# Rework of the kernel's tail: last batch's sum, final copies and final stores spread over more engines

A Trainium2 kernel in raw Bass, reviewed for correctness before it was run.

## The reference

~~~python
import numpy as np
import jax
import jax.numpy as jnp
def _softmax(x, axis=-1):
    return jax.nn.softmax(x, axis=axis)
def _gelu(x):
    return jax.nn.gelu(x, approximate=True)
def _silu(x):
    return jax.nn.silu(x)
def _sigmoid(x):
    return jax.nn.sigmoid(x)
def _layernorm(x, axis=-1, eps=1e-05):
    m = jnp.mean(x, axis=axis, keepdims=True)
    v = jnp.var(x, axis=axis, keepdims=True)
    return (x - m) / jnp.sqrt(v + eps)
def _scatter_add(tgt, idx, src, axis=0):
    return tgt.at[idx].add(src)
def _segment_sum(src, seg, n):
    return jax.ops.segment_sum(src, seg, n)
kernel_name = 'mk_cond_resid_d2_seqx_r8_de8ce0'
def setup_inputs(seed: int=0):
    np.random.seed(seed)
    _w = jnp.asarray
    def _rec_inputs():
        import jax
        import jax.numpy as jnp
        _rk = jax.random.key(seed)
        x = -0.0005207 + 1.001 * jax.random.normal(jax.random.fold_in(_rk, 1), (16, 128, 128), jnp.float32)
        _lenS = 128 - jax.random.randint(jax.random.fold_in(_rk, 7), (16,), 0, max(1, 128 // 4) + 1, jnp.int32)
        _lenS2 = 128 - jax.random.randint(jax.random.fold_in(_rk, 8), (16,), 0, max(1, 128 // 4) + 1, jnp.int32)
        fside_Bx8_0 = jax.random.uniform(jax.random.fold_in(_rk, 11), (16, 8), jnp.float32, 0.0, 0.556406)
        condB_sharedgateprob = jax.random.uniform(jax.random.fold_in(_rk, 12), (16,), jnp.float32, 0.0, 0.794948)
        itok_B_1_98 = jax.random.randint(jax.random.fold_in(_rk, 13), (16,), 1, 99, jnp.int32)
        return (x, fside_Bx8_0, condB_sharedgateprob, itok_B_1_98)
    x, fside_Bx8_0, condB_sharedgateprob, itok_B_1_98 = _rec_inputs()
    def _L0_cond_setup():
        import jax, jax.numpy as jnp
        import numpy as np
        E, B, S, D, F = (8, 2, 128, 128, 512)
        key = jax.random.key(seed)
        ks = jax.random.split(key, 9)
        sc_d = 1.0 / np.sqrt(D)
        sc_f = 1.0 / np.sqrt(F)
        hidden_states = jax.random.normal(ks[0], (B, S, D), dtype=jnp.float32)
        gating_probs = jax.nn.softmax(jax.random.normal(ks[1], (B, E), dtype=jnp.float32), axis=-1)
        shared_gate_prob = jax.nn.sigmoid(jax.random.normal(ks[2], (B, 1), dtype=jnp.float32))
        Wg = jax.random.normal(ks[3], (E, D, F), dtype=jnp.float32) * sc_d
        Wu = jax.random.normal(ks[4], (E, D, F), dtype=jnp.float32) * sc_d
        Wd = jax.random.normal(ks[5], (E, F, D), dtype=jnp.float32) * sc_f
        Sg = jax.random.normal(ks[6], (D, F), dtype=jnp.float32) * sc_d
        Su = jax.random.normal(ks[7], (D, F), dtype=jnp.float32) * sc_d
        Sd = jax.random.normal(ks[8], (F, D), dtype=jnp.float32) * sc_f
        return {'hidden_states': hidden_states, 'gating_probs': gating_probs, 'shared_gate_prob': shared_gate_prob, 'Wg': Wg, 'Wu': Wu, 'Wd': Wd, 'Sg': Sg, 'Su': Su, 'Sd': Sd}
    _L0_cond_all = _L0_cond_setup()
    _L0_cond_in = {k: v for k, v in _L0_cond_all.items() if k in ('Wg', 'Wu', 'Wd', 'Sg', 'Su', 'Sd')}
    del _L0_cond_all
    def _L1_cond_setup():
        import jax, jax.numpy as jnp
        import numpy as np
        B = 128
        D = 128
        K = 100
        key = jax.random.key(seed)
        kx, kt, ks = jax.random.split(key, 3)
        x = jax.random.normal(kx, (B, D, D), dtype=jnp.float32)
        T = jax.random.normal(kt, (K, D, D), dtype=jnp.float32)
        fwd_steps = jax.random.randint(ks, (B,), 1, K + 1, dtype=jnp.int64)
        return {'x': x, 'fwd_steps': fwd_steps, 'T': T}
    _L1_cond_all = _L1_cond_setup()
    _L1_cond_in = {k: v for k, v in _L1_cond_all.items() if k in ('T',)}
    del _L1_cond_all
    return {'x': x, 'fside_Bx8_0': fside_Bx8_0, 'condB_sharedgateprob': condB_sharedgateprob, 'itok_B_1_98': itok_B_1_98, 'L0_cond_Wg': _L0_cond_in['Wg'], 'L0_cond_Wu': _L0_cond_in['Wu'], 'L0_cond_Wd': _L0_cond_in['Wd'], 'L0_cond_Sg': _L0_cond_in['Sg'], 'L0_cond_Su': _L0_cond_in['Su'], 'L0_cond_Sd': _L0_cond_in['Sd'], 'L1_cond_T': _L1_cond_in['T']}
def reference(x, fside_Bx8_0, condB_sharedgateprob, itok_B_1_98, L0_cond_Wg, L0_cond_Wu, L0_cond_Wd, L0_cond_Sg, L0_cond_Su, L0_cond_Sd, L1_cond_T):
    import jax
    import jax.numpy as jnp
    def _L0_cond_ref(hidden_states, gating_probs, shared_gate_prob, Wg, Wu, Wd, Sg, Su, Sd):
        import jax, jax.numpy as jnp
        import numpy as np
        E, B, S, D, F = (8, 2, 128, 128, 512)
        h = hidden_states
        g = jnp.einsum('bsd,edf->ebsf', h, Wg)
        u = jnp.einsum('bsd,edf->ebsf', h, Wu)
        expert_outs = jnp.einsum('ebsf,efd->ebsd', jax.nn.silu(g) * u, Wd)
        expert_output = jnp.einsum('be,ebsd->bsd', gating_probs, expert_outs)
        shared = jnp.einsum('bsf,fd->bsd', jax.nn.silu(h @ Sg) * (h @ Su), Sd)
        sg = shared_gate_prob[:, :, None]
        return (1.0 - sg) * expert_output + sg * shared
    def _L1_cond_ref(x, fwd_steps, T):
        import jax, jax.numpy as jnp
        import numpy as np
        B = 128
        D = 128
        K = 100
        Tb = T[fwd_steps - 1]
        return jnp.einsum('bij,bjk->bik', Tb, x)
    x = x + _L0_cond_ref(x, fside_Bx8_0, condB_sharedgateprob[:, None], L0_cond_Wg, L0_cond_Wu, L0_cond_Wd, L0_cond_Sg, L0_cond_Su, L0_cond_Sd)
    x = x + _L1_cond_ref(x, itok_B_1_98, L1_cond_T)
    return x
_drawn_inputs = setup_inputs
def setup_inputs(seed=0):
    import zlib
    import numpy as np
    out = dict(_drawn_inputs(seed))
    spreads = {}
    factors = {}
    for name, (base, spread) in spreads.items():
        noise = np.random.default_rng([zlib.crc32(name.encode()), seed]).standard_normal(out[name].shape)
        drawn = base * np.exp(spread * noise) if base else spread * noise
        out[name] = jnp.asarray(drawn.astype(out[name].dtype))
    for name, factor in factors.items():
        out[name] = (out[name] * factor).astype(out[name].dtype)
    return out
~~~

## The kernel before

This version passed the check below.

~~~python
from contextlib import ExitStack
import concourse.bass as bass
from concourse import mybir
P = 128
F32 = mybir.dt.float32
F32R = mybir.dt.float32r
ALU = mybir.AluOpType
ACT = mybir.ActivationFunctionType
def moe_then_step_kernel(
    nc: bass.Bass,
    xT: bass.AP,
    side: bass.AP,
    step: bass.AP,
    W_gu0: bass.AP,
    W_gu1: bass.AP,
    W_gu: bass.AP,
    W_d0: bass.AP,
    W_all: bass.AP,
    TT: bass.AP,
    z: bass.AP,
    out: bass.AP,
):
    S, B, D = out.shape
    E = W_all.shape[0]
    NC = W_all.shape[2]
    K = TT.shape[0]
    assert S == P and D == P
    BT = 4
    NT = B // BT
    W = BT * S
    U = NT * NC
    N_LOOP = (E - 2) * U
    LATE = N_LOOP + U
    N = LATE + 2 * U
    HR = 4
    LAG = 2
    PEEL_ACT = 6
    PEEL_DVE = 5
    EARLY = 3
    assert NC == 4 and NT == 4 and E % 2 == 0
    groups = [(E - 2, t) for t in range(NT)]
    groups += [(E - 1, t) for t in range(NT - 1)] + [(E, t) for t in range(NT - 1)]
    groups += [(E - 1, NT - 1), (E, NT - 1)]
    def place(k):
        return k // U % 2, k % U // NC, k % NC
    def late_place(n):
        e, t = groups[(n - N_LOOP) // NC]
        return e % 2, t, n % NC
    with ExitStack() as ctx:
        def sb(name, shape, dt=F32):
            return ctx.enter_context(nc.sbuf_tensor(name, shape, dt))
        def sem(name):
            return ctx.enter_context(nc.semaphore(name))
        zero = sb("zero", [P, P])
        x_hi = sb("x_hi", [P, NT, W], F32R)
        x_lo = sb("x_lo", [P, NT, W], F32R)
        w_raw = sb("w_raw", [P, 2, NC, 3, P])
        w_hi = sb("w_hi", [P, 2, NC, 3, P], F32R)
        w_lo = sb("w_lo", [P, 2, NC, 3, P], F32R)
        silu_g = sb("silu_g", [P, 2, W])
        h_hi = sb("h_hi", [P, HR, W], F32R)
        h_lo = sb("h_lo", [P, HR, W], F32R)
        scaled = sb("scaled", [P, 2, W])
        acc = sb("acc", [P, NT, W])
        yT = sb("yT", [P, NT, W])
        yB = sb("yB", [P, NT - 1, W])
        y = sb("y", [P, B, D])
        res = sb("res", [P, B, D])
        T_plus = sb("T_plus", [P, B, P])
        ident = sb("ident", [P, P])
        side_b = sb("side_b", [P, (E + 1) * B])
        rest_b = sb("rest_b", [P, B])
        coef = sb("coef", [P, (E + 1) * B])
        silu_0 = sb("silu_0", [P, 1])
        g_bank = [ctx.enter_context(nc.psum_tensor(f"g_bank{i}", [P, W], F32)) for i in range(2)]
        u_bank = [ctx.enter_context(nc.psum_tensor(f"u_bank{i}", [P, W], F32)) for i in range(HR)]
        o_bank = [ctx.enter_context(nc.psum_tensor(f"o_bank{i}", [P, W], F32)) for i in range(2)]
        x_in = [sem(f"x_in{i}") for i in range(3)]
        wc0_in = [sem(f"wc0_in{i}") for i in range(3)]
        wd0_in = sem("wd0_in")
        w_in = [sem(f"w_in{s}") for s in range(2)]
        c_in = sem("c_in")
        T_in = sem("T_in")
        yB_done = sem("yB_done")
        z_out = sem("z_out")
        y_in = [sem(f"y_in{t}") for t in range(NT - 1)]
        late_done = sem("late_done")
        zero_done = sem("zero_done")
        ident_done = sem("ident_done")
        coef_step = sem("coef_step")
        x_rounded = sem("x_rounded")
        w0_rounded = sem("w0_rounded")
        w_rounded = sem("w_rounded")
        w_ready = sem("w_ready")
        g_done = sem("g_done")
        g_read = sem("g_read")
        u_done = sem("u_done")
        h_done = sem("h_done")
        h_rounded = sem("h_rounded")
        split_done = sem("split_done")
        o_done = sem("o_done")
        scaled_done = sem("scaled_done")
        acc_done = sem("acc_done")
        T_done = sem("T_done")
        yT_done = sem("yT_done")
        y_turned = sem("y_turned")
        y_done = sem("y_done")
        r_done = sem("r_done")
        res_done = sem("res_done")
        stored = sem("stored")
        parts = [(t * BT, BT) for t in range(NT - 1)] + [((NT - 1) * BT + b, 1) for b in range(BT)]
        last_part = len(parts) - 1
        parts_of = [[i for i, (b, _) in enumerate(parts) if b // BT == t] for t in range(NT)]
        def part_bank(i):
            b, nb = parts[i]
            return [o_bank[0], g_bank[0], o_bank[0]][i] if nb == BT else u_bank[b % BT]
        MOVED = NT - 1
        SUM = [LATE + NC * (NT + t) + LAG for t in range(MOVED)]
        SUM_BANK = [o_bank[(len(groups) - 1 - d) % 2] for d in (4, 3, 2, 0)]
        SCALE_LAST = LATE + 2 * U - LAG
        STEP_0 = LATE + 24
        COPY_0 = LATE + 25
        Q = 32
        block = ctx.enter_context(nc.Block())
        @block.sync
        def _(sp):
            def load_expert(slot, e):
                sp.dma_start(w_raw[:, slot, :, :, :], W_all[e, :, :, :, :].rearrange("a p c m f -> (a p) c m f")).then_inc(w_in[slot], 16)
            def load_x(t0, t1, s):
                sp.dma_start(acc[:, t0:t1, :], xT[t0:t1, :, :].rearrange("t p w -> p t w")).then_inc(s, 16)
            load_x(0, 1, x_in[0])
            sp.dma_start(w_raw[:, 0, 0, 0:2, :], W_gu0[:, :, :]).then_inc(wc0_in[0], 16)
            sp.dma_start(w_raw[:, 0, 1, 0:2, :], W_gu1[:, :, :]).then_inc(wc0_in[1], 16)
            sp.dma_start(w_raw[:, 0, 2:NC, 0:2, :], W_gu[:, :, :, :]).then_inc(wc0_in[2], 16)
            sp.dma_start(w_raw[:, 0, :, 2, :], W_d0[:, :, :]).then_inc(wd0_in, 16)
            load_x(1, 2, x_in[1])
            sp.dma_start(side_b[:, :], side).then_inc(c_in, 16)
            load_x(2, NT, x_in[2])
            load_expert(1, slice(0, 1))
            sp.wait_ge(split_done, EARLY)
            with sp.Fori(1, E // 2) as pair:
                for slot in range(2):
                    sp.wait_ge(w_ready, 2 * NC * pair + NC * (slot - 1))
                    load_expert(slot, bass.ds(2 * pair + slot - 1, 1))
            with sp.Fori(0, B) as b:
                which = sp.value_load(step[bass.ds(b, 1)].rearrange("(a n) -> a n", a=1), min_val=1, max_val=K)
                sp.dma_start(T_plus[:, bass.ds(b, 1), :], TT[bass.ds(which - 1, 1), :, :].rearrange("n j i -> j n i")).then_inc(T_in, 16)
            sp.wait_ge(w_ready, NC * (E - 1))
            load_expert(0, slice(E - 1, E))
            for t in range(MOVED):
                sp.wait_ge(yB_done, t + 1)
                sp.dma_start(z[t, :, :, :].rearrange("b p f -> p b f"),
                             yB[:, t, :].rearrange("p (b f) -> p b f", b=BT)).then_inc(z_out, 16)
                sp.wait_ge(z_out, 16 * (t + 1))
                for q in range(P // Q):
                    sp.dma_start(y[q * Q:(q + 1) * Q, t * BT:(t + 1) * BT, :].rearrange("p b (i c) -> p (b i) c", c=Q),
                                 z[t, :, :, q * Q:(q + 1) * Q].rearrange("b (i p) c -> p (b i) c", p=Q)).then_inc(y_in[t], 16)
            def store(first, last):
                b0, b1 = parts[first][0], parts[last][0] + parts[last][1]
                sp.dma_start(out[:, b0:b1, :], res[:, b0:b1, :]).then_inc(stored, 16)
            sp.wait_ge(res_done, 1)
            store(0, 0)
            sp.wait_ge(late_done, 1)
            store(1, 1)
            for first, last in [(NT - 2, NT - 2), (NT - 1, NT), (NT + 1, NT + 2)]:
                sp.wait_ge(res_done, last)
                store(first, last)
            sp.wait_ge(stored, 16 * (NT + 1))
        @block.gpsimd
        def _(pool):
            nc.gpsimd.memset(ident[:, :], 0.0).then_inc(ident_done, 1)
            pool.wait_ge(ident_done, 1)
            nc.gpsimd.affine_select(out=ident[:, :], in_=ident[:, :], compare_op=ALU.not_equal, fill=1.0, base=0,
                                    pattern=[[-1, P]], channel_multiplier=1).then_inc(ident_done, 1)
            def low_part(slot, c, m):
                return nc.gpsimd.tensor_tensor(w_lo[:, slot, c, m, :], w_raw[:, slot, c, m, :],
                                               w_hi[:, slot, c, m, :].bitcast(F32), ALU.subtract)
            def split_chunk(slot, c, count):
                nc.gpsimd.tensor_copy(w_hi[:, slot, c, :, :], w_raw[:, slot, c, :, :]).then_inc(w_rounded, 1)
                pool.wait_ge(w_rounded, count + 1)
                low_part(slot, c, slice(0, 3)).then_inc(w_ready, 1)
            pool.wait_ge(w0_rounded, 2)
            low_part(0, 0, slice(0, 2)).then_inc(w_ready, 1)
            pool.wait_ge(split_done, EARLY)
            low_part(0, 2, slice(0, 2)).then_inc(w_ready, 1)
            pool.wait_ge(w0_rounded, 4)
            low_part(0, slice(0, NC), 2).then_inc(w_ready, 1)
            low_part(0, 3, slice(0, 2)).then_inc(w_ready, 1)
            def split_x(t):
                pool.wait_ge(x_rounded, t + 1)
                nc.gpsimd.tensor_tensor(x_lo[:, t, :], acc[:, t, :], x_hi[:, t, :].bitcast(F32),
                                        ALU.subtract).then_inc(acc_done, 1)
            split_x(1)
            pool.wait_ge(c_in, 16)
            share_b = side_b[:, E * B:(E + 1) * B]
            nc.gpsimd.tensor_scalar(rest_b[:, :], share_b, -1.0, 1.0, ALU.mult, ALU.add).then_inc(coef_step, 1)
            nc.gpsimd.tensor_copy(coef[:, E * B:(E + 1) * B], share_b).then_inc(coef_step, 1)
            pool.wait_ge(coef_step, 2)
            nc.gpsimd.tensor_tensor(coef[:, 0:E * B].rearrange("p (e b) -> p e b", b=B),
                                    side_b[:, 0:E * B].rearrange("p (e b) -> p e b", b=B),
                                    rest_b[:, :].unsqueeze(1).to_broadcast([P, E, B]), ALU.mult).then_inc(coef_step, 1)
            for t in range(2, NT):
                split_x(t)
            def add_group(group, t):
                pool.wait_ge(acc_done, group + NT - 1)
                pool.wait_ge(scaled_done, group + 1)
                nc.gpsimd.tensor_tensor(acc[:, t, :], acc[:, t, :], scaled[:, t % 2, :], ALU.add).then_inc(acc_done, 1)
            def add_and_split(e, par, t):
                slot = (par + 1) % 2
                if t == 0:
                    pool.wait_ge(w_in[slot], 8 * e + 16)
                add_group(NT * (e + par) + t, t)
                if t < 2:
                    for c in (2 * t, 2 * t + 1):
                        split_chunk(slot, c, NC * (e + par) + c)
            with pool.Fori(0, E - 2, 2) as e:
                for par in range(2):
                    for t in range(NT):
                        add_and_split(e, par, t)
            for t in range(NT):
                add_and_split(E - 2, 0, t)
            for t in range(NT - 1):
                add_and_split(E - 2, 1, t)
            def add_unit(t):
                tile = slice(t * BT, (t + 1) * BT)
                nc.gpsimd.tensor_tensor(T_plus[:, tile, :], T_plus[:, tile, :],
                                        ident[:, :].unsqueeze(1).to_broadcast([P, BT, P]), ALU.add).then_inc(T_done, 1)
            pool.wait_ge(T_in, 16 * B)
            for t in range(NT):
                add_unit(t)
            add_group(E * NT - 1, NT - 1)
        @block.scalar
        def _(act):
            def silu(n, k):
                act.wait_ge(g_done, n + 1)
                nc.scalar.activation(silu_g[:, k % 2, :], g_bank[k % 2][:, :], ACT.Silu).then_inc(g_read, 1)
            def round_h(n, k):
                act.wait_ge(h_done, n + 1)
                nc.scalar.activation(h_hi[:, k % HR, :], u_bank[k % HR][:, :], ACT.Copy).then_inc(h_rounded, 1)
            def copy_y(i):
                b, nb = parts[i]
                act.wait_ge(y_turned, i - NT + 2)
                nc.scalar.activation(y[:, b:b + nb, :], part_bank(i)[:, 0:nb * D].rearrange("p (b d) -> p b d", b=nb),
                                     ACT.Copy).then_inc(y_done, 1)
            def round_x(t):
                act.wait_ge(x_in[min(t, 2)], 16)
                nc.scalar.activation(x_hi[:, t, :], acc[:, t, :], ACT.Copy).then_inc(x_rounded, 1)
            def round_w0(c, m):
                nc.scalar.activation(w_hi[:, 0, c, m, :], w_raw[:, 0, c, m, :], ACT.Copy).then_inc(w0_rounded, 1)
            act.wait_ge(zero_done, 1)
            nc.scalar.activation(silu_0[:, :], zero[:, 0:1], ACT.Silu)
            act.wait_ge(wc0_in[0], 16)
            for m in range(2):
                round_w0(0, m)
            act.wait_ge(wc0_in[1], 16)
            round_w0(1, slice(0, 2))
            silu(0, 0)
            act.wait_ge(wd0_in, 16)
            round_w0(slice(0, NC), 2)
            silu(1, 1)
            round_h(0, 0)
            round_x(1)
            for n in range(2, PEEL_ACT):
                silu(n, n)
                round_h(n - 1, n - 1)
                if n >= PEEL_ACT - 2:
                    round_x(NT - PEEL_ACT + n)
            with act.Fori(0, N - U, U) as n0:
                for k in range(PEEL_ACT, U + PEEL_ACT):
                    silu(n0 + k, k)
                    round_h(n0 + k - 1, k - 1)
            for n in range(N - U + PEEL_ACT, N + 1):
                if n < N:
                    silu(n, n)
                round_h(n - 1, n - 1)
            late = slice(BT, 2 * BT)
            act.wait_ge(r_done, 2)
            nc.scalar.activation(res[:, late, :], part_bank(1)[:, :].rearrange("p (b d) -> p b d", b=BT), ACT.Copy).then_inc(late_done, 1)
            for i in range(NT - 1, len(parts)):
                copy_y(i)
        @block.vector
        def _(dve):
            def make_h(n, k):
                dve.wait_ge(g_read, n + 1)
                dve.wait_ge(u_done, n + 1)
                nc.vector.tensor_tensor(u_bank[k % HR][:, :], u_bank[k % HR][:, :], silu_g[:, k % 2, :],
                                        ALU.mult).then_inc(h_done, 1)
            def split_h(n, k):
                dve.wait_ge(h_rounded, n + 1)
                nc.vector.tensor_tensor(h_lo[:, k % HR, :], u_bank[k % HR][:, :], h_hi[:, k % HR, :].bitcast(F32),
                                        ALU.subtract).then_inc(split_done, 1)
            def scale_group(m, t, done, bank):
                dve.wait_ge(o_done, done)
                dve.wait_ge(acc_done, m + NT - 2)
                nc.vector.tensor_tensor(scaled[:, t % 2, :].rearrange("p (b s) -> p b s", b=BT),
                                        bank[:, :].rearrange("p (b s) -> p b s", b=BT),
                                        coef[:, bass.ds(m * BT, BT)].unsqueeze(2).to_broadcast([P, BT, S]),
                                        ALU.mult).then_inc(scaled_done, 1)
            def add_shared(b):
                t, j = divmod(b, BT)
                s = slice(j * S, (j + 1) * S)
                nc.vector.scalar_tensor_tensor(out=yT[:, t, s], in0=SUM_BANK[t][:, s], scalar=coef[:, E * B + b:E * B + b + 1],
                                               in1=acc[:, t, s], op0=ALU.mult, op1=ALU.add).then_inc(yT_done, 1)
            def copy_result(i):
                b, nb = parts[i]
                dve.wait_ge(r_done, i + 1)
                nc.vector.tensor_copy(res[:, b:b + nb, :], part_bank(i)[:, 0:nb * D].rearrange("p (b d) -> p b d", b=nb))\
                    .then_inc(res_done, 1)
            nc.vector.memset(zero[:, :], 0.0).then_inc(zero_done, 1)
            dve.wait_ge(x_in[0], 16)
            nc.vector.tensor_copy(x_hi[:, 0, :], acc[:, 0, :]).then_inc(x_rounded, 1)
            dve.wait_ge(x_rounded, 1)
            nc.vector.tensor_tensor(x_lo[:, 0, :], acc[:, 0, :], x_hi[:, 0, :].bitcast(F32), ALU.subtract).then_inc(split_done, 1)
            dve.wait_ge(w0_rounded, 3)
            nc.vector.tensor_tensor(w_lo[:, 0, 1, 0:2, :], w_raw[:, 0, 1, 0:2, :], w_hi[:, 0, 1, 0:2, :].bitcast(F32),
                                    ALU.subtract).then_inc(split_done, 1)
            dve.wait_ge(wc0_in[2], 16)
            nc.vector.tensor_copy(w_hi[:, 0, 2:NC, 0:2, :], w_raw[:, 0, 2:NC, 0:2, :]).then_inc(split_done, 1)
            make_h(0, 0)
            make_h(1, 1)
            split_h(0, 0)
            for n in range(2, PEEL_DVE):
                make_h(n, n)
                split_h(n - 1, n - 1)
            with dve.Fori(0, (E - 1) * NT, NT) as m0:
                for k in range(PEEL_DVE, U + PEEL_DVE):
                    if k == NC + LAG:
                        dve.wait_ge(coef_step, 3)
                    if k in range(NC + LAG, U + PEEL_DVE, NC):
                        t = (k - NC - LAG) // NC
                        scale_group(m0 + t, t, m0 + t + 1, o_bank[t % 2])
                    make_h(m0 * NC + k, k)
                    split_h(m0 * NC + k - 1, k - 1)
            for n in range(LATE + PEEL_DVE, N + 1):
                if n in range(LATE + NC + LAG, SUM[0], NC):
                    t = (n - LATE - NC - LAG) // NC
                    scale_group((E - 1) * NT + t, t, (E - 1) * NT + t + 1, o_bank[t % 2])
                if n == SCALE_LAST:
                    scale_group(E * NT - 1, NT - 1, (E + 1) * NT - 1, o_bank[0])
                if n in SUM:
                    t = SUM.index(n)
                    dve.wait_ge(o_done, E * NT + t)
                    dve.wait_ge(acc_done, E * NT + t)
                    for j in range(BT):
                        add_shared(t * BT + j)
                if n - 1 in SUM:
                    t = SUM.index(n - 1)
                    dve.wait_ge(yT_done, BT * (t + 1))
                    nc.vector.transpose(yB[:, t, :], yT[:, t, :]).then_inc(yB_done, 1)
                if n == COPY_0:
                    copy_result(0)
                if n < N:
                    make_h(n, n)
                split_h(n - 1, n - 1)
            dve.wait_ge(o_done, (E + 1) * NT)
            dve.wait_ge(acc_done, NT - 1 + E * NT)
            for j in range(BT):
                add_shared((NT - 1) * BT + j)
            for i in range(NT - 2, len(parts)):
                copy_result(i)
        @block.tensor
        def _(pe):
            def product(bank, w, x_h, x_l, start, stop):
                nc.tensor.matmul(bank, w_hi[:, w[0], w[1], w[2], :], x_h, start=start, stop=False)
                nc.tensor.matmul(bank, w_hi[:, w[0], w[1], w[2], :], x_l, start=False, stop=False)
                return nc.tensor.matmul(bank, w_lo[:, w[0], w[1], w[2], :], x_h, start=False, stop=stop)
            def project_g(n, k, at):
                slot, t, c = at
                pe.wait_ge(g_read, n - 1)
                product(g_bank[k % 2][:, :], (slot, c, 0), x_hi[:, t, :], x_lo[:, t, :],
                        True, True).then_inc(g_done, 1)
            def project_u(n, k, at):
                slot, t, c = at
                if k >= LAG:
                    pe.wait_ge(split_done, EARLY + n + 1 - HR)
                product(u_bank[k % HR][:, :], (slot, c, 1), x_hi[:, t, :], x_lo[:, t, :],
                        True, True).then_inc(u_done, 1)
            def project_down(n, k, at):
                w = (at[0], at[2], 2)
                c, slot = k % NC, k % HR
                bank = o_bank[k // NC % 2]
                pe.wait_ge(h_rounded, n + 1)
                nc.tensor.matmul(bank[:, :], w_hi[:, w[0], w[1], w[2], :], h_hi[:, slot, :], start=c == 0, stop=False)
                nc.tensor.matmul(bank[:, :], w_lo[:, w[0], w[1], w[2], :], h_hi[:, slot, :], start=False, stop=False)
                pe.wait_ge(split_done, EARLY + n + 1)
                last = nc.tensor.matmul(bank[:, :], w_hi[:, w[0], w[1], w[2], :], h_lo[:, slot, :],
                                        start=False, stop=c == NC - 1)
                if c == NC - 1:
                    last.then_inc(o_done, 1)
            def turn_y(i):
                b, nb = parts[i]
                pe.wait_ge(yT_done, b + nb)
                for j in range(nb):
                    t, s = (b + j) // BT, ((b + j) % BT) * S
                    last = nc.tensor.transpose(part_bank(i)[:, j * D:(j + 1) * D], yT[:, t, s:s + S], ident[:, :])
                last.then_inc(y_turned, 1)
            def step_b(i, j):
                b, nb = parts[i]
                last = nc.tensor.matmul(part_bank(i)[:, j * D:(j + 1) * D], T_plus[:, b + j, :], y[:, b + j, :],
                                        start=True, stop=True)
                if j == nb - 1:
                    last.then_inc(r_done, 1)
            def wait_step(i):
                pe.wait_ge(T_done, parts[i][0] // BT + 1)
                if i < MOVED:
                    pe.wait_ge(y_in[i], 64)
                else:
                    pe.wait_ge(y_done, i - NT + 2)
            def step_y(i):
                wait_step(i)
                for j in range(parts[i][1]):
                    step_b(i, j)
            def warm_up(n):
                for _ in range(n):
                    nc.tensor.matmul(o_bank[1][:, 0:P], nought, nought, start=True, stop=True)
            nought = nc.const_aps.tensor(0.0, (P, P), F32)
            warm_up(8)
            def opening(x_part, w_part, start, stop):
                for bank, m in ((g_bank[0], 0), (u_bank[0], 1)):
                    last = nc.tensor.matmul(bank[:, :], w_part[:, 0, 0, m, :], x_part[:, 0, :], start=start, stop=stop)
                    if stop:
                        last.then_inc(u_done if m else g_done, 1)
            pe.wait_ge(x_rounded, 1)
            for bank, m in ((g_bank[0], 0), (u_bank[0], 1)):
                pe.wait_ge(w0_rounded, m + 1)
                nc.tensor.matmul(bank[:, :], w_hi[:, 0, 0, m, :], x_hi[:, 0, :], start=True, stop=False)
            pe.wait_ge(split_done, 1)
            opening(x_lo, w_hi, False, False)
            pe.wait_ge(w_ready, 1)
            opening(x_hi, w_lo, False, True)
            pe.wait_ge(w0_rounded, 3)
            nc.tensor.matmul(g_bank[1][:, :], w_hi[:, 0, 1, 0, :], x_hi[:, 0, :], start=True, stop=False)
            nc.tensor.matmul(g_bank[1][:, :], w_hi[:, 0, 1, 0, :], x_lo[:, 0, :], start=False, stop=False)
            pe.wait_ge(split_done, 2)
            nc.tensor.matmul(g_bank[1][:, :], w_lo[:, 0, 1, 0, :], x_hi[:, 0, :], start=False, stop=True).then_inc(g_done, 1)
            project_u(1, 1, place(1))
            with pe.Fori(0, E - 2, 2) as e:
                for k in range(LAG, 2 * U + LAG):
                    if k == LAG:
                        pe.wait_ge(w_ready, 2)
                    if k == LAG + 1:
                        pe.wait_ge(w_ready, NC)
                    if k % U == 0:
                        pe.wait_ge(w_ready, NC * (e + k // U + 1))
                    if k in range(NC, U, NC):
                        pe.wait_ge(acc_done, k // NC)
                    project_g(e * U + k, k, place(k))
                    project_u(e * U + k, k, place(k))
                    if k == LAG:
                        pe.wait_ge(w_ready, 3)
                    project_down(e * U + k - LAG, k - LAG, place(k - LAG))
            for n in range(N_LOOP + LAG, N):
                if n == LATE:
                    pe.wait_ge(w_ready, NC * E)
                if n in range(LATE + NC * (NT - 1), LATE + NC * NT):
                    pe.wait_ge(w_ready, NC * E + n % NC + 1)
                if n == STEP_0:
                    pe.wait_ge(yT_done, 2 * BT)
                    step_y(0)
                project_g(n, n, late_place(n))
                project_u(n, n, late_place(n))
                if n == STEP_0 + LAG:
                    pe.wait_ge(res_done, 1)
                if n == N - 1:
                    pe.wait_ge(yT_done, MOVED * BT)
                for d in {N - 2: [], N - 1: [N - 4, N - 3]}.get(n, [n - LAG]):
                    project_down(d, d, late_place(d))
            pe.wait_ge(g_read, N - 1)
            step_y(1)
            project_down(N - 2, N - 2, late_place(N - 2))
            project_down(N - 1, N - 1, late_place(N - 1))
            pe.wait_ge(scaled_done, E * NT)
            wait_step(MOVED - 1)
            step_b(MOVED - 1, 0)
            step_b(MOVED - 1, 1)
            turn_y(NT - 1)
            step_b(MOVED - 1, 2)
            turn_y(NT)
            step_b(MOVED - 1, 3)
            turn_y(NT + 1)
            turn_y(NT + 2)
            for j in range(BT):
                step_y(NT - 1 + j)
def kernel(**inputs):
    import numpy as _np
    import concourse.bacc as _bacc
    from concourse import mybir as _mybir
    from concourse.bass_utils import run_bass_kernel_spmd as _run
    P_, NC_ = 128, 4
    x = _np.asarray(inputs["x"])
    B_, S_, D_ = x.shape
    def pack(gate, up, down):
        e = gate.shape[0]
        g = gate.reshape(e, P_, NC_, P_)
        u = up.reshape(e, P_, NC_, P_)
        d = down.reshape(e, NC_, P_, P_).transpose(0, 2, 1, 3)
        return _np.stack([g, u, d], axis=3)
    routed = pack(*[_np.asarray(inputs[f"L0_cond_W{k}"]) for k in "gud"])
    shared = pack(*[_np.asarray(inputs[f"L0_cond_S{k}"])[None] for k in "gud"])
    side = _np.concatenate([_np.asarray(inputs["fside_Bx8_0"]).T.reshape(-1), _np.asarray(inputs["condB_sharedgateprob"])])
    laid = {
        "xT": x.transpose(2, 0, 1).reshape(D_, 4, -1).transpose(1, 0, 2),
        "side": _np.tile(side[None, :], (P_, 1)),
        "step": _np.asarray(inputs["itok_B_1_98"]),
        "W_gu0": routed[0, :, 0, 0:2],
        "W_gu1": routed[0, :, 1, 0:2],
        "W_gu": routed[0, :, 2:, 0:2],
        "W_d0": routed[0, :, :, 2],
        "W_all": _np.concatenate([routed[1:], shared], axis=0),
        "TT": _np.asarray(inputs["L1_cond_T"]).transpose(0, 2, 1),
    }
    nc = _bacc.Bacc("TRN2", target_bir_lowering=False, num_devices=1)
    arrays, args = {}, []
    for name in laid:
        a = _np.ascontiguousarray(laid[name])
        arrays[f"in_{name}"] = a
        args.append(nc.dram_tensor(f"in_{name}", a.shape, _mybir.dt.from_np(a.dtype), kind="ExternalInput").ap())
    args.append(nc.dram_tensor("turned_y", (3, 4, P_, P_), _mybir.dt.float32, kind="Internal").ap())
    args.append(nc.dram_tensor("out_y", (S_, B_, D_), _mybir.dt.float32, kind="ExternalOutput").ap())
    moe_then_step_kernel(nc, *args)
    r = _run(nc, [arrays], core_ids=[0])
    return _np.ascontiguousarray(_np.asarray(r.results[0]["out_y"]).transpose(1, 0, 2))
~~~

## The change

The change shortens the chain after the last expert group. The sum for batch 15 moves off the Vector engine: the Scalar engine multiplies its columns of the PSUM bank by the gate, and GpSimd adds the accumulator. The last four batches are then turned and stepped in the order 12, 13, 15, 14. Result copies are divided between Vector and Scalar, and the final store of two batches is issued from the Scalar queue.

~~~diff
--- before.py
+++ after.py
@@ -84,8 +84,10 @@
         yB_done = sem("yB_done")
         z_out = sem("z_out")
         y_in = [sem(f"y_in{t}") for t in range(NT - 1)]
         late_done = sem("late_done")
+        last_scaled = sem("last_scaled")
+        last_sum = sem("last_sum")
         zero_done = sem("zero_done")
         ident_done = sem("ident_done")
         coef_step = sem("coef_step")
         x_rounded = sem("x_rounded")
@@ -110,12 +112,16 @@
         stored = sem("stored")
         parts = [(t * BT, BT) for t in range(NT - 1)] + [((NT - 1) * BT + b, 1) for b in range(BT)]
         last_part = len(parts) - 1
         parts_of = [[i for i, (b, _) in enumerate(parts) if b // BT == t] for t in range(NT)]
+        def stepped(i):
+            return 1 + (i if i < NT - 1 else NT - 1 + IN_TURN.index(i))
         def part_bank(i):
             b, nb = parts[i]
             return [o_bank[0], g_bank[0], o_bank[0]][i] if nb == BT else u_bank[b % BT]
         MOVED = NT - 1
+        IN_TURN = [NT - 1, NT, NT + 2, NT + 1]
+        last_cols = slice((BT - 1) * S, BT * S)
         SUM = [LATE + NC * (NT + t) + LAG for t in range(MOVED)]
         SUM_BANK = [o_bank[(len(groups) - 1 - d) % 2] for d in (4, 3, 2, 0)]
         SCALE_LAST = LATE + 2 * U - LAG
         STEP_0 = LATE + 24
@@ -161,11 +167,13 @@
             sp.wait_ge(res_done, 1)
             store(0, 0)
             sp.wait_ge(late_done, 1)
             store(1, 1)
-            for first, last in [(NT - 2, NT - 2), (NT - 1, NT), (NT + 1, NT + 2)]:
-                sp.wait_ge(res_done, last)
-                store(first, last)
+            sp.wait_ge(res_done, 2)
+            store(NT - 2, NT - 2)
+            sp.wait_ge(res_done, 3)
+            sp.wait_ge(late_done, 2)
+            store(NT - 1, NT)
             sp.wait_ge(stored, 16 * (NT + 1))
         @block.gpsimd
         def _(pool):
             nc.gpsimd.memset(ident[:, :], 0.0).then_inc(ident_done, 1)
@@ -228,8 +236,11 @@
             pool.wait_ge(T_in, 16 * B)
             for t in range(NT):
                 add_unit(t)
             add_group(E * NT - 1, NT - 1)
+            pool.wait_ge(acc_done, NT - 1 + E * NT)
+            pool.wait_ge(last_scaled, 1)
+            nc.gpsimd.tensor_tensor(yT[:, NT - 1, last_cols], acc[:, NT - 1, last_cols], scaled[:, 0, 0:S], ALU.add).then_inc(last_sum, 1)
         @block.scalar
         def _(act):
             def silu(n, k):
                 act.wait_ge(g_done, n + 1)
@@ -238,9 +249,9 @@
                 act.wait_ge(h_done, n + 1)
                 nc.scalar.activation(h_hi[:, k % HR, :], u_bank[k % HR][:, :], ACT.Copy).then_inc(h_rounded, 1)
             def copy_y(i):
                 b, nb = parts[i]
-                act.wait_ge(y_turned, i - NT + 2)
+                act.wait_ge(y_turned, IN_TURN.index(i) + 1)
                 nc.scalar.activation(y[:, b:b + nb, :], part_bank(i)[:, 0:nb * D].rearrange("p (b d) -> p b d", b=nb),
                                      ACT.Copy).then_inc(y_done, 1)
             def round_x(t):
                 act.wait_ge(x_in[min(t, 2)], 16)
@@ -272,13 +283,25 @@
             for n in range(N - U + PEEL_ACT, N + 1):
                 if n < N:
                     silu(n, n)
                 round_h(n - 1, n - 1)
-            late = slice(BT, 2 * BT)
-            act.wait_ge(r_done, 2)
-            nc.scalar.activation(res[:, late, :], part_bank(1)[:, :].rearrange("p (b d) -> p b d", b=BT), ACT.Copy).then_inc(late_done, 1)
-            for i in range(NT - 1, len(parts)):
+            def copy_late(i):
+                b, nb = parts[i]
+                act.wait_ge(r_done, stepped(i))
+                nc.scalar.activation(res[:, b:b + nb, :], part_bank(i)[:, 0:nb * D].rearrange("p (b d) -> p b d", b=nb),
+                                     ACT.Copy).then_inc(late_done, 1)
+            copy_late(1)
+            act.wait_ge(o_done, (E + 1) * NT)
+            act.wait_ge(acc_done, NT - 1 + E * NT)
+            nc.scalar.activation(scaled[:, 0, 0:S], SUM_BANK[NT - 1][:, last_cols], ACT.Copy,
+                                 scale=coef[:, (E + 1) * B - 1:(E + 1) * B]).then_inc(last_scaled, 1)
+            for i in IN_TURN:
                 copy_y(i)
+            copy_late(NT)
+            copy_late(NT + 1)
+            act.wait_ge(late_done, 3)
+            act.wait_ge(res_done, 4)
+            act.dma_start(out[:, B - 2:B, :], res[:, B - 2:B, :]).then_inc(stored, 16)
         @block.vector
         def _(dve):
             def make_h(n, k):
                 dve.wait_ge(g_read, n + 1)
@@ -302,9 +325,9 @@
                 nc.vector.scalar_tensor_tensor(out=yT[:, t, s], in0=SUM_BANK[t][:, s], scalar=coef[:, E * B + b:E * B + b + 1],
                                                in1=acc[:, t, s], op0=ALU.mult, op1=ALU.add).then_inc(yT_done, 1)
             def copy_result(i):
                 b, nb = parts[i]
-                dve.wait_ge(r_done, i + 1)
+                dve.wait_ge(r_done, stepped(i))
                 nc.vector.tensor_copy(res[:, b:b + nb, :], part_bank(i)[:, 0:nb * D].rearrange("p (b d) -> p b d", b=nb))\
                     .then_inc(res_done, 1)
             nc.vector.memset(zero[:, :], 0.0).then_inc(zero_done, 1)
             dve.wait_ge(x_in[0], 16)
@@ -353,11 +376,11 @@
                     make_h(n, n)
                 split_h(n - 1, n - 1)
             dve.wait_ge(o_done, (E + 1) * NT)
             dve.wait_ge(acc_done, NT - 1 + E * NT)
-            for j in range(BT):
+            for j in range(BT - 1):
                 add_shared((NT - 1) * BT + j)
-            for i in range(NT - 2, len(parts)):
+            for i in (NT - 2, NT - 1, NT + 2):
                 copy_result(i)
         @block.tensor
         def _(pe):
             def product(bank, w, x_h, x_l, start, stop):
@@ -388,9 +411,12 @@
                 if c == NC - 1:
                     last.then_inc(o_done, 1)
             def turn_y(i):
                 b, nb = parts[i]
-                pe.wait_ge(yT_done, b + nb)
+                if i == last_part:
+                    pe.wait_ge(last_sum, 1)
+                else:
+                    pe.wait_ge(yT_done, b + nb)
                 for j in range(nb):
                     t, s = (b + j) // BT, ((b + j) % BT) * S
                     last = nc.tensor.transpose(part_bank(i)[:, j * D:(j + 1) * D], yT[:, t, s:s + S], ident[:, :])
                 last.then_inc(y_turned, 1)
@@ -404,9 +430,9 @@
                 pe.wait_ge(T_done, parts[i][0] // BT + 1)
                 if i < MOVED:
                     pe.wait_ge(y_in[i], 64)
                 else:
-                    pe.wait_ge(y_done, i - NT + 2)
+                    pe.wait_ge(y_done, IN_TURN.index(i) + 1)
             def step_y(i):
                 wait_step(i)
                 for j in range(parts[i][1]):
                     step_b(i, j)
@@ -470,18 +496,17 @@
             project_down(N - 2, N - 2, late_place(N - 2))
             project_down(N - 1, N - 1, late_place(N - 1))
             pe.wait_ge(scaled_done, E * NT)
             wait_step(MOVED - 1)
-            step_b(MOVED - 1, 0)
-            step_b(MOVED - 1, 1)
+            for j in range(3):
+                step_b(MOVED - 1, j)
             turn_y(NT - 1)
-            step_b(MOVED - 1, 2)
             turn_y(NT)
             step_b(MOVED - 1, 3)
+            turn_y(NT + 2)
             turn_y(NT + 1)
-            turn_y(NT + 2)
-            for j in range(BT):
-                step_y(NT - 1 + j)
+            for i in IN_TURN:
+                step_y(i)
 def kernel(**inputs):
     import numpy as _np
     import concourse.bacc as _bacc
     from concourse import mybir as _mybir
~~~

## The check

The check is the build for the chip, then a run in the instruction-level simulator with its race detector on. The run must end, and the outputs must be finite and agree with the reference within bounds. The ways it can end:

A. it passes
B. a data race: two accesses to the same memory (SBUF, PSUM or DRAM) that nothing orders, a PSUM bank conflict among them
C. a semaphore race: a wait that different increments can meet, or an increment or clear that is not ordered with a wait and can change what the wait sees
D. deadlock or hang: instructions wait on each other for ever, whether the build finds the cycle, the simulator stops, or the run times out
E. NaN or inf turns up in an output or on the way
F. wrong values: finite, but they differ from the reference by more than the check allows
G. a read of memory that was never written or still holds another tile's data, or an access out of bounds
H. the build refuses the kernel: no space, an operand or instruction that the hardware rules do not allow, or a check of the builder such as low-precision accumulation
I. the chip stops the program with an error

## The review, before the run

Constants: E=8, NT=NC=BT=4, U=16, LATE=112, N=144. Parts 0–2 hold four batches each and parts 3–6 one each. `IN_TURN` is [3, 4, 6, 5].

**PSUM bank of the last sum (least trusted).** `SUM_BANK[3]` is `o_bank[(12-1-0)%2]`, which is `o_bank[1]`.
- Vector reads columns 0:384 of it in `for j in range(BT - 1): add_shared(...)`, after `o_done` 36 and `acc_done` 35.
- Scalar now reads columns 384:512 of the same bank in `nc.scalar.activation(scaled[:, 0, 0:S], SUM_BANK[NT - 1][:, last_cols], ...)`, after the same two waits.
- No semaphore runs between these two streams. `last_scaled` goes only to GpSimd, and Scalar never waits for `yT_done`.
- Scalar's earlier work, `copy_late(1)`, needs `r_done` 2. PE raises that before the last two `project_down` calls, so Scalar should be free at about the moment `o_done` reaches 36.
- Three Vector operations of 128 columns and one Scalar operation then overlap in one bank, over all four quadrants.

The Trainium skill's PSUM page says two engines in one bank and quadrant collide even on disjoint columns, reads against reads included. The old code never did this: only Vector read `o_bank`, and Vector and Scalar reads of `u_bank` are chained by semaphores (`h_done` and `h_rounded` in the units, `y_turned`, `y_done` and `r_done` in the tail). The columns do not overlap and neither access writes, so a detector of plain byte races would stay silent. One that applies the bank rule would report it.

**`scaled[:, 0, 0:S]` reused.** Its last Vector writer is group 30 (t=2), and its last GpSimd reader is `add_group(30, 2)`. Scalar waits for `acc_done` 3+32=35, which follows both. GpSimd's new add waits for `last_scaled`. Safe.

**`acc` and `yT`.** GpSimd waits for its own `acc_done` 35 before reading `acc` again. It writes columns 384:512 of `yT[:, 3]` while Vector writes 0:384, so they are disjoint. PE reads the last columns after `last_sum` 1. Safe.

**`yT_done`.** The total falls from 16 to 15. The largest remaining wait is `turn_y(5)` with b+nb=15. `turn_y(6)` uses `last_sum` instead. Safe.

**Turn order.** PE turns 3, 4, 6, 5, so `y_turned` counts 1..4. `copy_y` and `wait_step` both use `IN_TURN.index(i) + 1`. Safe.

**`r_done`.** PE raises it for parts 0, 1, 2, 3, 4, 6, 5. `stepped` gives 1, 2, 3, 4, 5, 6, 7 in that order. Safe.

**Result copies and stores.**
- Vector copies parts 0, 2, 3, 6, so `res_done` reaches 4. Scalar copies 1, 4, 5, so `late_done` reaches 3.
- SP stores batches 12–13 after `res_done` 3 and `late_done` 2.
- Scalar stores 14–15 after `late_done` 3 and `res_done` 4, so its own write is waited for too.
- Four SP stores and one Scalar store give `stored` 80, and the only wait is for 80. No partial sum can satisfy it.

**PE writes to PSUM.** Turns and final steps use `u_bank[0..3]`, after `split_done` covered every `split_h`. Each step overwrites its turned bank only after the matching `y_done`. `step_b` of part 2 goes to `o_bank[0]`, freed by `scaled_done` 32. `o_bank[1]` has no later PE write.

**Deadlock.** Scalar emits `last_scaled` before any `copy_y`. GpSimd's final add needs nothing from the final turns. PE reaches `turn_y(6)` with both able to proceed. No cycle.

**Operands and numerics.** `coef[:, (E + 1) * B - 1]` is column 143, the same as `E * B + 15`. A Copy with a [P,1] scale is an ordinary scale operand, written by GpSimd long before. The product then add differs from the fused Vector form by at most rounding. No new SBUF is allocated, and GpSimd touches no PSUM.

Everything closes except the concurrent Vector and Scalar reads of `o_bank[1]`. The open question is whether the detector counts two reads as a bank conflict.

A 0.37, B 0.54, C 0.02, D 0.02, E 0.005, F 0.01, G 0.005, H 0.02, I 0.01

Forecast: B.

## The result

The version failed with a data race.

~~~text
PsumBankConflict: PSUM bank conflict (core 0): DVE READ(o_bank1) and the earlier Activation READ(o_bank1) both use PSUM bank 7, partitions 0-31, and nothing orders them: the earlier instruction is Activation instruction #298 and engine DVE is only synchronized with Activation instructions through #296. Two engines may not access one 2048-byte PSUM bank within the same 32-partition quadrant at the same time, reads included and whether or not their bytes overlap (here partitions 0-127 on Activation and 0-127 on DVE): the bank is one single-ported RAM per partition and the hardware does not arbitrate. On trn2 the NEFF runs to completion and NRT reports TRAINIUM_NC_ERROR_TYPE_PSUM_COLLISION (NRT_EXEC_COMPLETED_WITH_ERR, code 1004), a colliding read can return corrupted data and a colliding Activation or DVE write is mostly dropped; measured for every pairing of a PE write, an Activation read or write and a DVE read or write in one block, clean across quadrants and across banks. Order the two with a semaphore wait, or put them on different banks. (neuron-cc's scheduler fences such pairs, in a pass concourse does not run; Tile serializes the accesses to each PSUM bank.)
Prior Instruction I-521 : ACT Activation wait:S[acc_done]>=35 out=[dt.float32@scaled_set:[[1024, 128], [1, 128]]] in=[dt.float32@o_bank1_set+384:[[512, 128], [1, 128]], 0, dt.float32@coef_set+143:[[144, 128], [1, 1]], 0] func=ActivationFunctionType.Copy  update:S[last_scaled]++1
Current Instruction I-916 : DVE TensorScalarPtr wait:S[acc_done]>=35 out=[dt.float32@yT_set+1536:[[2048, 128], [1, 128]]] in=[dt.float32@o_bank1_set:[[512, 128], [1, 128]], dt.float32@coef_set+140:[[144, 128], [1, 1]], dt.float32@acc_set+1536:[[2048, 128], [1, 128]]] op0=AluOpType.mult reverse0=False op1=AluOpType.add reverse1=False apply_transpose=False is_tensor_scalar_addr=False is_scalar_tensor_tensor=True is_tensor_tensor_scan=False negate_second_output=False  update:S[yT_done]++1
~~~

## The repair

A later version passed the same check. Against the failing version:

~~~diff
--- before.py
+++ after.py
@@ -52,8 +52,8 @@
         def sem(name):
             return ctx.enter_context(nc.semaphore(name))
         zero = sb("zero", [P, P])
-        x_hi = sb("x_hi", [P, NT, W], F32R)
-        x_lo = sb("x_lo", [P, NT, W], F32R)
+        x_hi = sb("x_hi", [P, NT + 1, W], F32R)
+        x_lo = sb("x_lo", [P, NT + 1, W], F32R)
         w_raw = sb("w_raw", [P, 2, NC, 3, P])
         w_hi = sb("w_hi", [P, 2, NC, 3, P], F32R)
         w_lo = sb("w_lo", [P, 2, NC, 3, P], F32R)
@@ -85,11 +85,10 @@
         z_out = sem("z_out")
         y_in = [sem(f"y_in{t}") for t in range(NT - 1)]
         late_done = sem("late_done")
-        last_scaled = sem("last_scaled")
-        last_sum = sem("last_sum")
         zero_done = sem("zero_done")
         ident_done = sem("ident_done")
         coef_step = sem("coef_step")
+        xs_step = sem("xs_step")
         x_rounded = sem("x_rounded")
         w0_rounded = sem("w0_rounded")
         w_rounded = sem("w_rounded")
@@ -113,16 +112,12 @@
         parts = [(t * BT, BT) for t in range(NT - 1)] + [((NT - 1) * BT + b, 1) for b in range(BT)]
         last_part = len(parts) - 1
         parts_of = [[i for i, (b, _) in enumerate(parts) if b // BT == t] for t in range(NT)]
-        def stepped(i):
-            return 1 + (i if i < NT - 1 else NT - 1 + IN_TURN.index(i))
         def part_bank(i):
             b, nb = parts[i]
             return [o_bank[0], g_bank[0], o_bank[0]][i] if nb == BT else u_bank[b % BT]
         MOVED = NT - 1
-        IN_TURN = [NT - 1, NT, NT + 2, NT + 1]
-        last_cols = slice((BT - 1) * S, BT * S)
         SUM = [LATE + NC * (NT + t) + LAG for t in range(MOVED)]
-        SUM_BANK = [o_bank[(len(groups) - 1 - d) % 2] for d in (4, 3, 2, 0)]
+        SUM_BANK = [o_bank[(len(groups) - 1 - d) % 2] for d in (4, 3, 2)]
         SCALE_LAST = LATE + 2 * U - LAG
         STEP_0 = LATE + 24
         COPY_0 = LATE + 25
@@ -209,6 +204,13 @@
                                     rest_b[:, :].unsqueeze(1).to_broadcast([P, E, B]), ALU.mult).then_inc(coef_step, 1)
             for t in range(2, NT):
                 split_x(t)
+            share = coef[:, E * B + B - BT:E * B + B].unsqueeze(2).to_broadcast([P, BT, S])
+            nc.gpsimd.tensor_tensor(yT[:, NT - 1, :].rearrange("p (b s) -> p b s", b=BT),
+                                    acc[:, NT - 1, :].rearrange("p (b s) -> p b s", b=BT), share, ALU.mult).then_inc(xs_step, 1)
+            pool.wait_ge(xs_step, 1)
+            nc.gpsimd.tensor_copy(x_hi[:, NT, :], yT[:, NT - 1, :]).then_inc(xs_step, 1)
+            pool.wait_ge(xs_step, 2)
+            nc.gpsimd.tensor_tensor(x_lo[:, NT, :], yT[:, NT - 1, :], x_hi[:, NT, :].bitcast(F32), ALU.subtract).then_inc(xs_step, 1)
             def add_group(group, t):
                 pool.wait_ge(acc_done, group + NT - 1)
                 pool.wait_ge(scaled_done, group + 1)
@@ -237,9 +239,6 @@
             for t in range(NT):
                 add_unit(t)
             add_group(E * NT - 1, NT - 1)
-            pool.wait_ge(acc_done, NT - 1 + E * NT)
-            pool.wait_ge(last_scaled, 1)
-            nc.gpsimd.tensor_tensor(yT[:, NT - 1, last_cols], acc[:, NT - 1, last_cols], scaled[:, 0, 0:S], ALU.add).then_inc(last_sum, 1)
         @block.scalar
         def _(act):
             def silu(n, k):
@@ -250,7 +249,7 @@
                 nc.scalar.activation(h_hi[:, k % HR, :], u_bank[k % HR][:, :], ACT.Copy).then_inc(h_rounded, 1)
             def copy_y(i):
                 b, nb = parts[i]
-                act.wait_ge(y_turned, IN_TURN.index(i) + 1)
+                act.wait_ge(y_turned, i - NT + 2)
                 nc.scalar.activation(y[:, b:b + nb, :], part_bank(i)[:, 0:nb * D].rearrange("p (b d) -> p b d", b=nb),
                                      ACT.Copy).then_inc(y_done, 1)
             def round_x(t):
@@ -286,18 +285,14 @@
                 round_h(n - 1, n - 1)
             def copy_late(i):
                 b, nb = parts[i]
-                act.wait_ge(r_done, stepped(i))
+                act.wait_ge(r_done, i + 1)
                 nc.scalar.activation(res[:, b:b + nb, :], part_bank(i)[:, 0:nb * D].rearrange("p (b d) -> p b d", b=nb),
                                      ACT.Copy).then_inc(late_done, 1)
             copy_late(1)
-            act.wait_ge(o_done, (E + 1) * NT)
-            act.wait_ge(acc_done, NT - 1 + E * NT)
-            nc.scalar.activation(scaled[:, 0, 0:S], SUM_BANK[NT - 1][:, last_cols], ACT.Copy,
-                                 scale=coef[:, (E + 1) * B - 1:(E + 1) * B]).then_inc(last_scaled, 1)
-            for i in IN_TURN:
+            for i in range(NT - 1, len(parts)):
                 copy_y(i)
             copy_late(NT)
-            copy_late(NT + 1)
+            copy_late(NT + 2)
             act.wait_ge(late_done, 3)
             act.wait_ge(res_done, 4)
             act.dma_start(out[:, B - 2:B, :], res[:, B - 2:B, :]).then_inc(stored, 16)
@@ -326,7 +321,7 @@
                                                in1=acc[:, t, s], op0=ALU.mult, op1=ALU.add).then_inc(yT_done, 1)
             def copy_result(i):
                 b, nb = parts[i]
-                dve.wait_ge(r_done, stepped(i))
+                dve.wait_ge(r_done, i + 1)
                 nc.vector.tensor_copy(res[:, b:b + nb, :], part_bank(i)[:, 0:nb * D].rearrange("p (b d) -> p b d", b=nb))\
                     .then_inc(res_done, 1)
             nc.vector.memset(zero[:, :], 0.0).then_inc(zero_done, 1)
@@ -377,9 +372,10 @@
                 split_h(n - 1, n - 1)
             dve.wait_ge(o_done, (E + 1) * NT)
             dve.wait_ge(acc_done, NT - 1 + E * NT)
-            for j in range(BT - 1):
-                add_shared((NT - 1) * BT + j)
-            for i in (NT - 2, NT - 1, NT + 2):
+            for half in range(2):
+                s = slice(half * 2 * S, (half + 1) * 2 * S)
+                nc.vector.tensor_tensor(yT[:, NT - 1, s], o_bank[1][:, s], acc[:, NT - 1, s], ALU.add).then_inc(yT_done, 1)
+            for i in (NT - 2, NT - 1, NT + 1):
                 copy_result(i)
         @block.tensor
         def _(pe):
@@ -392,11 +388,12 @@
                 pe.wait_ge(g_read, n - 1)
                 product(g_bank[k % 2][:, :], (slot, c, 0), x_hi[:, t, :], x_lo[:, t, :],
                         True, True).then_inc(g_done, 1)
-            def project_u(n, k, at):
+            def project_u(n, k, at, scaled_x=False):
                 slot, t, c = at
+                xt = NT if scaled_x else t
                 if k >= LAG:
                     pe.wait_ge(split_done, EARLY + n + 1 - HR)
-                product(u_bank[k % HR][:, :], (slot, c, 1), x_hi[:, t, :], x_lo[:, t, :],
+                product(u_bank[k % HR][:, :], (slot, c, 1), x_hi[:, xt, :], x_lo[:, xt, :],
                         True, True).then_inc(u_done, 1)
             def project_down(n, k, at):
                 w = (at[0], at[2], 2)
@@ -412,10 +409,7 @@
                     last.then_inc(o_done, 1)
             def turn_y(i):
                 b, nb = parts[i]
-                if i == last_part:
-                    pe.wait_ge(last_sum, 1)
-                else:
-                    pe.wait_ge(yT_done, b + nb)
+                pe.wait_ge(yT_done, MOVED * BT + (b - MOVED * BT) // 2 + 1)
                 for j in range(nb):
                     t, s = (b + j) // BT, ((b + j) % BT) * S
                     last = nc.tensor.transpose(part_bank(i)[:, j * D:(j + 1) * D], yT[:, t, s:s + S], ident[:, :])
@@ -431,7 +425,7 @@
                 if i < MOVED:
                     pe.wait_ge(y_in[i], 64)
                 else:
-                    pe.wait_ge(y_done, IN_TURN.index(i) + 1)
+                    pe.wait_ge(y_done, i - NT + 2)
             def step_y(i):
                 wait_step(i)
                 for j in range(parts[i][1]):
@@ -484,7 +478,9 @@
                     pe.wait_ge(yT_done, 2 * BT)
                     step_y(0)
                 project_g(n, n, late_place(n))
-                project_u(n, n, late_place(n))
+                if n == N - NC:
+                    pe.wait_ge(xs_step, 3)
+                project_u(n, n, late_place(n), n >= N - NC)
                 if n == STEP_0 + LAG:
                     pe.wait_ge(res_done, 1)
                 if n == N - 1:
@@ -502,10 +498,10 @@
             turn_y(NT - 1)
             turn_y(NT)
             step_b(MOVED - 1, 3)
+            turn_y(NT + 1)
             turn_y(NT + 2)
-            turn_y(NT + 1)
-            for i in IN_TURN:
-                step_y(i)
+            for j in range(BT):
+                step_y(NT - 1 + j)
 def kernel(**inputs):
     import numpy as _np
     import concourse.bacc as _bacc
~~~

## Which parts matter

Each of these was run through the same check:

- only the part of the repair at lines 289 to 329 (from `act.wait_ge(r_done, stepped(i))`) of the failing version: deadlocked ("DeadlockException: Deadlock detected! / simulate(): machine quiescent with 16 timeline(s) still parked — deadlock: /   core 0 I-154: parked on SemWait { wait: SyncWait { sync_type: semaphore, id: 140, ant_name: Some("res_done"), wait_mode: sem_ge_imm, wait_value: Some(3), wait_reg: None }, receive_overhead_ns: 0 }")
- only the part of the repair at lines 380 to 418 (from `for j in range(BT - 1):`) of the failing version: failed with a data race, as before
- the repair without its part at lines 55 to 89 (from `x_hi = sb("x_hi", [P, NT, W], F32R)`) of the failing version: was refused by the build ("IndexError: index 4 for dimension 1 is out of range [0, 4) for [128, 4, 512]. Note bass does not support negative indexing. /   line 543, in kernel: moe_then_step_kernel(nc, *args) /   line 174, in moe_then_step_kernel: @block.gpsimd")

## Why

**The fault.** After the last expert group, two engines read one PSUM bank with nothing to order them.

- The new Scalar line is `nc.scalar.activation(scaled[:, 0, 0:S], SUM_BANK[NT - 1][:, last_cols], ACT.Copy,`. `SUM_BANK[3]` is `o_bank[(12 - 1 - 0) % 2]`, that is `o_bank[1]`, and `last_cols` is 384:512.
- Vector runs `for j in range(BT - 1): add_shared((NT - 1) * BT + j)` and reads columns 0:384 of the same bank.

Both engines wait for `o_done` 36 and `acc_done` 35 and for nothing from each other. `last_scaled` is waited for only by GpSimd, and Scalar never waits for `yT_done` there.

**How the message arises.** The Vector instruction reads `coef_set+140` and writes `yT_set+1536`. That is batch 12, j=0, because 8\*16+12 = 140 and 3\*512 = 1536. The Scalar one reads `o_bank1_set+384` with `coef_set+143`, batch 15.

The numbers #296 and #298 fit a count of activations alone. There is one for `silu_0`, four `round_w0`, three `round_x`, 144 `silu` and 144 `round_h`, which makes 296. `copy_late(1)` is then the 297th and the new one the 298th. Vector's last link to Scalar is `split_h` with n=143, which waits for `h_rounded` 144, the 296th. The waits on `o_done` and `acc_done` bring nothing later.

The columns are disjoint and both accesses are reads. The rule is per bank and quadrant, so that does not help. The two `g_bank`, four `u_bank` and two `o_bank` tensors fill eight banks, which matches `o_bank1` being bank 7.

**What removes it.** The repair deletes Scalar's read of `o_bank[1]`. Vector alone then reads that bank, after PE's `o_done`. The other lines make the deletion possible:

- GpSimd scales x by the gate into `x_hi[:, NT, :]` and `x_lo[:, NT, :]`.
- The last four `project_u` calls use that copy, so `o_bank[1]` already holds the gated result. The up projection is linear, so the factor carries through.
- Vector only adds: `nc.vector.tensor_tensor(yT[:, NT - 1, s], o_bank[1][:, s], acc[:, NT - 1, s], ALU.add)`.

This cures the conflict, since the second reader is gone. The return from `IN_TURN` and `stepped` to natural order has no part in it.

**The partial runs.**

- Lines 380 to 418 alone change Vector and PE but keep Scalar's read. A data race remains, with the two reads still unordered in the code, so the Vector form is not the cure by itself.
- Lines 289 to 329 alone delete Scalar's read and change the order and waits of the copies. No bank conflict is reported, but the run deadlocks. In GpSimd, `pool.wait_ge(last_scaled, 1)` stands before the add that raises `last_sum`, and the only increment of `last_scaled` was in the deleted line. In PE, `turn_y(NT + 2)` waits for `last_sum` and stands before the steps of parts 3 to 6. `r_done` therefore stops at 3 and Vector parks in `copy_result(3)`, with `res_done` at 2. SP's `sp.wait_ge(res_done, 3)` comes later in that chain and is the parked wait printed.
- Without lines 55 to 89, index 4 does not fit `x_hi`. That says only that the new scheme needs the larger tiles.

**A smaller repair, not run:** put `act.wait_ge(yT_done, NT * BT - 1)` before Scalar's activation. It would order the two readers and give up their overlap.

**Not settled:** whether and for how long the two reads would overlap in time, and whether the failing version's values were otherwise right.

## On a chip

It would do harm if the two reads meet in time: the Trainium skill's PSUM page and the tool message say that an Activation read against a Vector read of one bank and quadrant raises `PSUM_COLLISION`, ends with status 1004 and can return wrong data. Both engines wait for the same `o_done` and `acc_done` values, so an overlap is likely, but no run on a chip is shown.

## The review in hindsight

The review forecast B and named the right place. The deciding step was to resolve `SUM_BANK[3]` to `o_bank[1]`, see that Scalar and Vector both wait only for `o_done` 36 and `acc_done` 35, and write "No semaphore runs between these two streams." It then asked about the bank instead of the bytes, which is the rule that the tool applied.

One step was sound but not needed for the forecast. It supported the case with timing ("Scalar should be free at about the moment `o_done` reaches 36"), which the finding does not need. The message turns on order alone: Vector is synchronized with Scalar only through #296, which is `round_h` of n=143 when the activations are counted.

It left 0.37 on A because two disjoint reads might not count. The page it cited already includes reads against reads and disjoint columns, so the doubt was only about the detector. Its checks of `yT_done`, `r_done`, `late_done`, `res_done`, `stored` and the turn order agree with the code, and nothing in the runs contradicts them.

## What to carry to other kernels

When work on one PSUM tensor is split between Vector and Scalar, check order per 2 KiB bank and 32-partition quadrant, not per column; two unordered reads of disjoint columns in one bank and quadrant still conflict. Two engines that wait for the same producer are not ordered with each other by that: look for a chain of semaphore waits that leads from one to the other. When removing an instruction that carries an increment, find every wait on that semaphore first, since here a partial run that removed the read and left the wait on `last_scaled` in place deadlocked.
